# A change to a kernel

A Trainium2 kernel in Tile. Each change is traced through the code before it is run; then its result is given, and at the end why.

## The reference

~~~python
import numpy as np
import jax
import jax.numpy as jnp
def _softmax(x, axis=-1):
    return jax.nn.softmax(x, axis=axis)
def _gelu(x):
    return jax.nn.gelu(x, approximate=True)
def _silu(x):
    return jax.nn.silu(x)
def _sigmoid(x):
    return jax.nn.sigmoid(x)
def _layernorm(x, axis=-1, eps=1e-05):
    m = jnp.mean(x, axis=axis, keepdims=True)
    v = jnp.var(x, axis=axis, keepdims=True)
    return (x - m) / jnp.sqrt(v + eps)
def _scatter_add(tgt, idx, src, axis=0):
    return tgt.at[idx].add(src)
def _segment_sum(src, seg, n):
    return jax.ops.segment_sum(src, seg, n)
kernel_name = 'mk_seq_postln_d1_jaxref_r4_66ff6c'
def setup_inputs(seed: int=0):
    np.random.seed(seed)
    _w = jnp.asarray
    def _L0_attn_setup():
        import jax, jax.numpy as jnp
        import numpy as np
        HID = 512
        H = 16
        QLR = 384
        KVLR = 128
        DN = 128
        DR = 64
        DV = 128
        DQ = DN + DR
        B = 2
        S = 512
        THETA = 10000.0
        EPS = 1e-06
        def rms_norm(x, w, eps=EPS):
            x32 = x.astype(jnp.float32)
            var = jnp.mean(x32 * x32, axis=-1, keepdims=True)
            return (w * (x32 * jax.lax.rsqrt(var + eps))).astype(x.dtype)
        def rotate_half(x):
            x1, x2 = jnp.split(x, 2, axis=-1)
            return jnp.concatenate((-x2, x1), axis=-1)
        def rope_tables(seq_len, dim, base=THETA):
            inv_freq = 1.0 / base ** (jnp.arange(0, dim, 2, dtype=jnp.float32) / dim)
            t = jnp.arange(seq_len, dtype=jnp.float32)
            freqs = jnp.outer(t, inv_freq)
            emb = jnp.concatenate((freqs, freqs), -1)
            return (jnp.cos(emb), jnp.sin(emb))
        key = jax.random.key(seed)
        ks = jax.random.split(key, 8)
        sd = lambda fan_in: 1.0 / np.sqrt(fan_in)
        return {'hidden_states': jax.random.normal(ks[0], (B, S, HID), jnp.float32), 'w_qa': jax.random.normal(ks[1], (QLR, HID), jnp.float32) * sd(HID), 'q_a_ln_w': jnp.ones((QLR,), jnp.float32), 'w_qb': jax.random.normal(ks[2], (H * DQ, QLR), jnp.float32) * sd(QLR), 'w_kva': jax.random.normal(ks[3], (KVLR + DR, HID), jnp.float32) * sd(HID), 'kv_a_ln_w': jnp.ones((KVLR,), jnp.float32), 'w_kvb': jax.random.normal(ks[4], (H * (DN + DV), KVLR), jnp.float32) * sd(KVLR), 'w_o': jax.random.normal(ks[5], (HID, H * DV), jnp.float32) * sd(H * DV)}
    _L0_attn_in = _L0_attn_setup()
    def _L0_ffn_setup():
        import jax, jax.numpy as jnp
        import numpy as np
        key = jax.random.key(seed)
        k1, k2, k3, k4 = jax.random.split(key, 4)
        B, S, D_IN, D_OUT = (4, 1024, 512, 512)
        x = jax.random.normal(k1, (B, S, D_IN), dtype=jnp.float32)
        weight = jax.random.normal(k2, (D_OUT, D_IN), dtype=jnp.float32) * 0.02
        scale_weight = jax.random.uniform(k3, (D_OUT,), dtype=jnp.float32, minval=0.5, maxval=1.5)
        bias = jax.random.normal(k4, (D_OUT,), dtype=jnp.float32) * 0.02
        return {'x': x, 'weight': weight, 'scale_weight': scale_weight, 'bias': bias}
    _L0_ffn_in = _L0_ffn_setup()
    _d = {'L0_attn_hidden_states': _L0_attn_in['hidden_states'], 'L0_attn_w_qa': _L0_attn_in['w_qa'], 'L0_attn_q_a_ln_w': _L0_attn_in['q_a_ln_w'], 'L0_attn_w_qb': _L0_attn_in['w_qb'], 'L0_attn_w_kva': _L0_attn_in['w_kva'], 'L0_attn_kv_a_ln_w': _L0_attn_in['kv_a_ln_w'], 'L0_attn_w_kvb': _L0_attn_in['w_kvb'], 'L0_attn_w_o': _L0_attn_in['w_o'], 'L0_ffn_weight': _L0_ffn_in['weight'], 'L0_ffn_scale_weight': _L0_ffn_in['scale_weight'], 'L0_ffn_bias': _L0_ffn_in['bias']}
    _x0 = _d['L0_attn_hidden_states']
    _d['L0_attn_hidden_states'] = jax.random.normal(jax.random.fold_in(jax.random.key(seed), 1), (1, 2048, 512), dtype=_x0.dtype)
    del _x0
    return _d
def reference(L0_attn_hidden_states, L0_attn_w_qa, L0_attn_q_a_ln_w, L0_attn_w_qb, L0_attn_w_kva, L0_attn_kv_a_ln_w, L0_attn_w_kvb, L0_attn_w_o, L0_ffn_weight, L0_ffn_scale_weight, L0_ffn_bias):
    def _L0_attn_ref(hidden_states, w_qa, q_a_ln_w, w_qb, w_kva, kv_a_ln_w, w_kvb, w_o):
        import jax, jax.numpy as jnp
        import numpy as np
        HID = 512
        H = 16
        QLR = 384
        KVLR = 128
        DN = 128
        DR = 64
        DV = 128
        DQ = DN + DR
        B = 2
        S = 512
        THETA = 10000.0
        EPS = 1e-06
        def rms_norm(x, w, eps=EPS):
            x32 = x.astype(jnp.float32)
            var = jnp.mean(x32 * x32, axis=-1, keepdims=True)
            return (w * (x32 * jax.lax.rsqrt(var + eps))).astype(x.dtype)
        def rotate_half(x):
            x1, x2 = jnp.split(x, 2, axis=-1)
            return jnp.concatenate((-x2, x1), axis=-1)
        def rope_tables(seq_len, dim, base=THETA):
            inv_freq = 1.0 / base ** (jnp.arange(0, dim, 2, dtype=jnp.float32) / dim)
            t = jnp.arange(seq_len, dtype=jnp.float32)
            freqs = jnp.outer(t, inv_freq)
            emb = jnp.concatenate((freqs, freqs), -1)
            return (jnp.cos(emb), jnp.sin(emb))
        b, s, _ = hidden_states.shape
        scale = DQ ** (-0.5)
        cos, sin = rope_tables(s, DR)
        cq = rms_norm(hidden_states @ w_qa.T, q_a_ln_w)
        q = (cq @ w_qb.T).reshape(b, s, H, DQ).transpose(0, 2, 1, 3)
        q_nope, q_pe = (q[..., :DN], q[..., DN:])
        q_pe = q_pe * cos + rotate_half(q_pe) * sin
        ckv = hidden_states @ w_kva.T
        k_pe = ckv[..., KVLR:].reshape(b, s, 1, DR).transpose(0, 2, 1, 3)
        k_pe = k_pe * cos + rotate_half(k_pe) * sin
        ckv_l = rms_norm(ckv[..., :KVLR], kv_a_ln_w)
        kv = (ckv_l @ w_kvb.T).reshape(b, s, H, DN + DV).transpose(0, 2, 1, 3)
        k_nope, v = (kv[..., :DN], kv[..., DN:])
        q_full = jnp.concatenate([q_nope, q_pe], axis=-1)
        k_full = jnp.concatenate([k_nope, jnp.broadcast_to(k_pe, (b, H, s, DR))], axis=-1)
        scores = jnp.einsum('bhqd,bhkd->bhqk', q_full, k_full) * scale
        causal = jnp.triu(jnp.ones((s, s), dtype=bool), k=1)
        scores = jnp.where(causal, -jnp.inf, scores)
        attn = jax.nn.softmax(scores.astype(jnp.float32), axis=-1).astype(q_full.dtype)
        out = jnp.einsum('bhqk,bhkd->bhqd', attn, v)
        out = out.transpose(0, 2, 1, 3).reshape(b, s, H * DV)
        return out @ w_o.T
    def _L0_ffn_ref(x, weight, scale_weight, bias):
        import jax, jax.numpy as jnp
        import numpy as np
        w = weight * scale_weight[:, None]
        out = jnp.einsum('bsi,oi->bso', x, w) + bias
        return out
    x = L0_attn_hidden_states
    x = _layernorm(x + _L0_attn_ref(x, L0_attn_w_qa, L0_attn_q_a_ln_w, L0_attn_w_qb, L0_attn_w_kva, L0_attn_kv_a_ln_w, L0_attn_w_kvb, L0_attn_w_o), axis=-1)
    x = _layernorm(x + _L0_ffn_ref(x, L0_ffn_weight, L0_ffn_scale_weight, L0_ffn_bias), axis=-1)
    return x
_drawn_inputs = setup_inputs
def setup_inputs(seed=0):
    import zlib
    import numpy as np
    out = dict(_drawn_inputs(seed))
    spreads = {'L0_attn_q_a_ln_w': (1.0, 0.6), 'L0_attn_kv_a_ln_w': (1.0, 0.2)}
    factors = {'L0_ffn_bias': 3.389}
    for name, (base, spread) in spreads.items():
        noise = np.random.default_rng([zlib.crc32(name.encode()), seed]).standard_normal(out[name].shape)
        drawn = base * np.exp(spread * noise) if base else spread * noise
        out[name] = jnp.asarray(drawn.astype(out[name].dtype))
    for name, factor in factors.items():
        out[name] = (out[name] * factor).astype(out[name].dtype)
    return out
~~~

## The kernel

This version passes the check below. Parts that the changes do not touch are left out, as marked.

~~~python
import math
from contextlib import ExitStack
import concourse.bass as bass
import concourse.tile as tile
from concourse import mybir
from concourse._compat import with_exitstack
from concourse.masks import make_identity
F16 = mybir.dt.float16
BF16 = mybir.dt.bfloat16
F32 = mybir.dt.float32
F32R = mybir.dt.float32r
AF = mybir.ActivationFunctionType
ALU = mybir.AluOpType
AX = mybir.AxisListType
PSUM = bass.MemoryType.PSUM
DRAM = bass.MemoryType.DRAM
P = 128
S = 2048
HID = 512
H = 16
LT = 3
KT = 4
NB = 4
QB = 512
NPAIR = H // 2
SM_SCALE = 192 ** -0.5
V_UP = 1024.0
# ... lines 28 to 41 left out
def mla_block(ctx: ExitStack, tc: tile.TileContext, a, out):
    nc = tc.nc
    dram = ctx.enter_context(tc.tile_pool(name="dram", bufs=1, space=DRAM))
    const = ctx.enter_context(tc.tile_pool(name="const", bufs=1))
    small = ctx.enter_context(tc.tile_pool(name="small", bufs=6))
    def move(queue, dst, src):
        queue.dma_start(dst.bitcast(F32), src.bitcast(F32))
    def split(ps, h, l, scale=None):
        if scale is None:
            nc.scalar.activation(h, ps, AF.Copy)
            nc.vector.tensor_tensor(l, ps, h.bitcast(F32), ALU.subtract)
        else:
            nc.scalar.activation(h, ps, AF.Copy, scale=scale)
            nc.vector.scalar_tensor_tensor(l, ps, scale, h.bitcast(F32), ALU.mult, ALU.subtract)
    cq_d = [dram.tile([P, 2, LT, QB], F32R, name=f"cq_d{b}") for b in range(NB)]
# ... lines 57 to 63 stand in the diff
    nc.vector.tensor_copy(identb, ident)
    maskb = const.tile([P, P], BF16, name="maskb")
    nc.gpsimd.dma_start(maskb, a["mask"])
    ones = const.tile([P, 1], F32, name="ones")
    nc.vector.memset(ones, 1.0)
    nhalf = const.tile([P, 4], F32, name="nhalf")
    nc.vector.memset(nhalf, -0.5)
    qln = const.tile([P, LT], F32, name="qln")
    nc.scalar.dma_start(qln, a["qln"])
    kvln = const.tile([P, 1], F32, name="kvln")
    nc.scalar.dma_start(kvln, a["kvln"])
# ... lines 75 to 151 stand in the diff
                for x_, w_ in ((xh, wkv[0]), (xh, wkv[1]), (xl, wkv[0])):
                    nc.tensor.matmul(ps[:, :256], x_[:, kt, cols], w_[:, kt, :], start=n == 0, stop=n == 11)
                    n += 1
# ... lines 155 to 185 stand in the diff
                    nc.tensor.matmul(
# ... lines 187 to 224 stand in the diff
                    nc.tensor.matmul(
                        ps, w[:, i, lt, x * P : (x + 1) * P], cq[:, k, lt, :], start=n == 0, stop=n == 8
                    )
                    n += 1
            for k in range(2):
                nc.vector.tensor_tensor(prod[:, k, x, :], ps, cs[:, k ^ x, :], ALU.mult)
            yield
# ... lines 232 to 257 stand in the diff
                    nc.tensor.matmul(
                        ps, w[:, i, lt, j * P : (j + 1) * P], cq[:, k, lt, :], start=n == 0, stop=n == 8
                    )
                    n += 1
            split(ps, qn[:, 0, j, :], qn[:, 1, j, :], kvln)
            if j == 1:
                state["qn", b, p] = qn
            yield
# ... lines 266 to 274 stand in the diff
        pe = state["pe", b, p // 2]
        qh, ql = qn[:, 0, j, qs], qn[:, 1, j, qs]
        qp = pe[:, 2 * (p % 2) + j, qs]
        ops = [(qh, Kn, 0), (qh, Kn, 1), (ql, Kn, 0), (qp, Kp, 0), (qp, Kp, 1)]
        n = 0
        for lhs, K, i in ops:
            nc.tensor.matmul(ps[:, :w], lhs, K[:, i, c0 : c0 + w], start=n == 0, stop=n == 4)
# ... lines 282 to 288 stand in the diff
        nt = len(cks)
# ... lines 290 to 296 stand in the diff
                score(ps[:, ci, :], c0, w, b, p, j, qt, d if 0 <= d < w else None)
            v = ps[:, : len(ck), :w]
            nc.vector.tensor_reduce(neg[:, ti : ti + 1], v, axis=AX.XY, op=ALU.max, negate=True)
            tiles.append((v, ck[0][0], len(ck), w))
        bias = small.tile([P, 1], F32, tag="bias", name="bias")
        if nt == 1:
            nc.vector.tensor_scalar(bias, neg[:, 0:1], r, None, ALU.mult)
        else:
            nc.vector.tensor_scalar(bias, neg[:, 0:1], neg[:, 1:2], r, ALU.min, ALU.mult)
        pr = pool.tile([P, nk], F32, tag="pr", name=f"pr{b}_{p}_{qt}_{j}")
        sums = small.tile([P, 2], F32, tag="sums", name="sums")
        for ti, (v, c0, n, w) in enumerate(tiles):
            nc.scalar.activation(
                pr[:, c0 : c0 + n * w].rearrange("p (a c) -> p a c", a=n),
# ... lines 311 to 313 left out
                scale=r,
                accum_out=sums[:, ti : ti + 1],
            )
        inv = small.tile([P, 1], F32, tag="inv", name="inv")
        if nt == 1:
            nc.vector.tensor_scalar(inv, sums[:, 0:1], 1.0 / P_UP, None, ALU.mult)
# ... lines 320 to 337 stand in the diff
        nc.vector.tensor_reduce(neg, ps[:, :, :nk], axis=AX.X, op=ALU.max, negate=True)
        bias = small.tile([P, 2], F32, tag="bias", name="bias")
        nc.vector.tensor_scalar(bias, neg, r, None, ALU.mult)
        pr = pool.tile([P, 2, nk], F32, tag="pr", name=f"pr{b}_{p}_{qt}")
        sums = small.tile([P, 2], F32, tag="sums", name="sums")
        for j in range(2):
            nc.scalar.activation(
                pr[:, j, :], ps[:, j, :nk], AF.Exp, bias=bias[:, j : j + 1], scale=r, accum_out=sums[:, j : j + 1]
            )
# ... lines 347 to 352 stand in the diff
            nc.scalar.activation(hl[:, j, 0, :], pr[:, j, :], AF.Copy, scale=iv)
            nc.vector.scalar_tensor_tensor(hl[:, j, 1, :], pr[:, j, :], iv, hl[:, j, 0, :], ALU.mult, ALU.subtract)
        nc.sync.dma_start_transpose(
# ... lines 356 to 376 stand in the diff
            try:
                next(fillers[0])
                n -= 1
            except StopIteration:
                fillers.pop(0)
# ... lines 382 to 462 stand in the diff
    def layer_norm(dst, src):
        st = small.tile([P, 6], F32, tag="bn", name="bn")
        nc.vector.bn_stats(st, src)
        mv = small.tile([P, 2], F32, tag="mv", name="mv")
        nc.vector.bn_aggr(mv, st)
# ... lines 468 to 521 stand in the diff
    wqa = np.asarray(i["L0_attn_w_qa"])
    wqb = np.asarray(i["L0_attn_w_qb"]).reshape(H, 192, LT * P)
    wkva = np.asarray(i["L0_attn_w_kva"])
    wkvb = np.asarray(i["L0_attn_w_kvb"]).reshape(H, 256, P)
    wo = np.asarray(i["L0_attn_w_o"])
    d = {}
    d["x"] = x.reshape(S // P, P, HID)
    d["xT"] = x.T.reshape(KT, P, 2 * NB, 256).transpose(2, 1, 0, 3)
    pe = wkva[P:]
    w = np.concatenate([wkva[:P], pe, pe[32:], pe[:32]], 0)
    d["wkv"] = w.T.reshape(KT, P, 256).transpose(1, 0, 2)
# ... lines 533 to 536 left out
    wpe = wqb[:, P:].reshape(4, 4, 2, 32, LT, P)
# ... lines 538 to 549 left out
    csq = np.stack([np.tile(cos.T, (4, 1)), np.tile(sin.T, (4, 1))], 1)
    d["csq"] = csq.reshape(P, 2, NB, QB).transpose(2, 0, 1, 3)
    csk = np.stack([np.concatenate([cos, cos], 1), np.concatenate([-sin, sin], 1)], 1)
    d["csk"] = csk.reshape(2 * NB, 2, P, 2, 64).transpose(0, 2, 1, 3, 4)
    d["mask"] = np.triu(np.full((P, P), NEG, f32), 1)
    return {k: np.ascontiguousarray(v) for k, v in d.items()}
def kernel(**inputs):
    import concourse.bacc as bacc
    from concourse.bass_utils import run_bass_kernel_spmd
    arrays = _layout(inputs)
    nc = bacc.Bacc("TRN2", target_bir_lowering=False, num_devices=1)
    args = {
        k: nc.dram_tensor(f"in_{k}_dram", v.shape, mybir.dt.from_np(v.dtype), kind="ExternalInput").ap()
# ... lines 563 to 569 stand in the diff
~~~

## The check

Each version is built for the chip and then run in the instruction-level simulator with its race detector on. The run must end, and the outputs must be finite and agree with the reference within bounds. A version can fail by a data race, a semaphore race, a deadlock, NaN or inf, wrong values, a read of memory that it has not written, or a refusal by the build. The simulator fills memory that was never written with NaN and refuses most reads of bytes that still belong to an earlier tile. Tile gives a tile its slot at its first write; tiles of one tag take their slots in the order in which the code first writes them, while other ready work may be reordered; a deadlock over slots is found when the kernel is built.

## Change 1, to the kernel above

~~~diff
--- before.py
+++ after.py
@@ -57,7 +57,8 @@
     wq_d = [dram.tile([P, 2, LT, 512], F32R, name=f"wq_d{g}") for g in range(4)]
     wpe_d = [dram.tile([P, 2, LT, 256], F32R, name=f"wpe_d{g}") for g in range(4)]
     wvo_d = [dram.tile([P, 2, 2, HID], F32R, name=f"wvo_d{p}") for p in range(NPAIR)]
-    ot_d = [dram.tile([P, H, P], F32, name=f"ot_d{t}") for t in range(S // P)]
+    pe_d = [dram.tile([2, 2, P, QB], F32R, name=f"pe_d{g}") for g in range(2)]
+    ot_d = [[dram.tile([P, 4, 256], F32, name=f"ot_d{b}_{p}") for p in range(NPAIR)] for b in range(NB)]
     ident = const.tile([P, P], F32, name="ident")
     make_identity(nc, ident)
     identb = const.tile([P, P], BF16, name="identb")
@@ -75,77 +76,90 @@
     kvln_o = const.tile([P, 1], F32, name="kvln_o")
     nc.vector.tensor_scalar_mul(kvln_o, kvln, 1.0 / (V_UP * P_UP))
     rq = const.tile([P, S // P], F32, name="rq")
-    ctx_b = ctx.enter_context(ExitStack())
-    kv = ctx_b.enter_context(tc.tile_pool(name="kv", bufs=1))
+    ctx_kv = ctx.enter_context(ExitStack())
+    kv = ctx_kv.enter_context(tc.tile_pool(name="kv", bufs=1))
     Kn = kv.tile([P, 2, S], F32R, name="Kn")
     Kp = kv.tile([P, 2, S], F32R, name="Kp")
     V = [kv.tile([P, 2, 4, P], F16, name=f"V{b}") for b in range(NB)]
-    blk = ctx_b.enter_context(tc.tile_pool(name="blk", bufs=1))
-    ps_s = ctx_b.enter_context(tc.tile_pool(name="ps_s", bufs=3, space=PSUM))
-    ps_m = ctx_b.enter_context(tc.tile_pool(name="ps_m", bufs=2, space=PSUM))
-    ctx_a = ExitStack()
+    blk = ctx.enter_context(tc.tile_pool(name="blk", bufs=2, side="right"))
+    ctx_p = ctx.enter_context(ExitStack())
+    prj = ctx_p.enter_context(tc.tile_pool(name="prj", bufs=1, side="right"))
+    psum = {}
+    ctx_a = ctx.enter_context(ExitStack())
+    psum["m"] = ctx_a.enter_context(tc.tile_pool(name="ps_m0", bufs=4, space=PSUM, side="right"))
+    psum["s"] = ctx_a.enter_context(tc.tile_pool(name="ps_s0", bufs=2, space=PSUM))
     blk0 = ctx_a.enter_context(tc.tile_pool(name="blk0", bufs=2))
     pa = ctx_a.enter_context(tc.tile_pool(name="pa", bufs=1))
     pa2 = ctx_a.enter_context(tc.tile_pool(name="pa2", bufs=2))
-    def load_split(src, shape, name, queue, pieces):
-        h = pa.tile(shape, F32R, name=f"{name}_h")
-        l = pa.tile(shape, F32R, name=f"{name}_l")
-        for i in range(pieces):
-            raw = pa2.tile([P] + list(shape[2:]), F32, tag="wraw", name=f"{name}_raw{i}")
-            queue.dma_start(raw, src[:, i])
-            split(raw, h[:, i], l[:, i])
+    def load_split(src, n, name, queue, step):
+        h = pa.tile([P, KT, n], F32R, name=f"{name}_h")
+        l = pa.tile([P, KT, n], F32R, name=f"{name}_l")
+        for i in range(0, KT, step):
+            raw = pa2.tile([P, step, n], F32, tag="wraw", name=f"{name}_raw{i}", bufs=3)
+            queue.dma_start(raw, src[:, i : i + step])
+            split(raw, h[:, i : i + step], l[:, i : i + step])
         return h, l
-    def weights_q(g):
+    def weights_q(g, direct=None):
         wk = pa.tile([P, 4, P], F32, tag="wk", name=f"wk{g}")
         nc.sync.dma_start(wk, a["wk"][:, 4 * g : 4 * g + 4])
         for lt in range(LT):
             sc = qln[:, lt : lt + 1]
-            raw = pa2.tile([P, 4, P], F32, tag="wraw", name=f"wqb{g}_{lt}")
+            raw = pa2.tile([P, 4, P], F32, tag="wraw", name=f"wqb{g}_{lt}", bufs=3)
             nc.sync.dma_start(raw, a["wqb"][g, :, lt])
-            ps = ps_m.tile([P, 512], F32, tag="m", name=f"ps_wq{g}_{lt}")
+            ps = psum["m"].tile([P, 512], F32, tag="m", name=f"ps_wq{g}_{lt}")
             for j in range(4):
                 nc.tensor.matmul(ps[:, j * P : (j + 1) * P], raw[:, j, :], wk[:, j, :], start=True, stop=True)
             st = pa2.tile([P, 2, 512], F32R, tag="st", name=f"wst{g}_{lt}")
-            split(ps, st[:, 0], st[:, 1], sc)
-            move(nc.gpsimd, wq_d[g][:, :, lt], st)
+            if direct is None:
+                split(ps, st[:, 0], st[:, 1], sc)
+                move(nc.sync, wq_d[g][:, :, lt], st)
+            else:
+                to = direct[0][:, :, lt]
+                split(ps[:, :256], to[:, 0], to[:, 1], sc)
+                split(ps[:, 256:], st[:, 0, 256:], st[:, 1, 256:], sc)
+                move(nc.sync, wq_d[g][:, :, lt, :256], to)
+                move(nc.sync, wq_d[g][:, :, lt, 256:], st[:, :, 256:])
             yield
         for lt in range(LT):
             sc = qln[:, lt : lt + 1]
-            raw = pa2.tile([P, 256], F32, tag="wraw", name=f"rpe{g}_{lt}")
+            raw = pa2.tile([P, 256], F32, tag="wraw", name=f"rpe{g}_{lt}", bufs=3)
             nc.sync.dma_start(raw, a["wpe"][:, lt, g])
-            st = pa2.tile([P, 2, 256], F32R, tag="st", name=f"wpst{g}_{lt}")
-            split(raw, st[:, 0], st[:, 1], sc)
-            move(nc.gpsimd, wpe_d[g][:, :, lt], st)
+            if direct is None:
+                to = pa2.tile([P, 2, 256], F32R, tag="st", name=f"wpst{g}_{lt}")
+            else:
+                to = direct[1][:, :, lt]
+            split(raw, to[:, 0], to[:, 1], sc)
+            move(nc.sync, wpe_d[g][:, :, lt], to)
     def weights_o(h):
         wv = pa.tile([P, P], F32, tag="wv", name=f"wv{h}")
         nc.sync.dma_start(wv, a["wv"][:, h])
-        wo = pa2.tile([P, HID], F32, tag="wraw", name=f"wo{h}")
+        wo = pa2.tile([P, HID], F32, tag="wraw", name=f"wo{h}", bufs=3)
         nc.sync.dma_start(wo, a["wo"][:, h])
-        ps = ps_m.tile([P, 512], F32, tag="m", name=f"ps_wo{h}")
+        ps = psum["m"].tile([P, 512], F32, tag="m", name=f"ps_wo{h}")
         nc.tensor.matmul(ps, wv, wo, start=True, stop=True)
         st = pa2.tile([P, 2, HID], F32R, tag="st", name=f"wost{h}")
         split(ps, st[:, 0], st[:, 1], kvln_o)
-        move(nc.gpsimd, wvo_d[h // 2][:, :, h % 2], st)
+        move(nc.sync, wvo_d[h // 2][:, :, h % 2], st)
         yield
     def rsqrt(dst, ms, n, eps):
         t = small.tile([P, 4], F32, tag="rs", name="rs_t")
         nc.gpsimd.tensor_scalar_add(t[:, :n], ms, eps)
         nc.gpsimd.tensor_tensor(dst, t[:, :n], nhalf[:, :n], ALU.pow)
-    def project_x(hb, wkv, wqa):
+    def project_x(hb, wkv, wqa, direct=None):
         b, o = hb // 2, (hb % 2) * 256
         half = slice(o, o + 256)
-        xh = pa.tile([P, KT, 256], F32R, tag="xh", name=f"xh{hb}")
-        xl = pa.tile([P, KT, 256], F32R, tag="xl", name=f"xl{hb}")
-        for kt in range(KT):
-            xr = pa2.tile([P, 256], F32, tag="xr", name=f"xr{hb}_{kt}")
-            nc.sync.dma_start(xr, a["xT"][hb, :, kt])
-            split(xr, xh[:, kt, :], xl[:, kt, :])
+        xh = pa2.tile([P, KT, 256], F32R, tag="xh", name=f"xh{hb}")
+        xl = pa2.tile([P, KT, 256], F32R, tag="xl", name=f"xl{hb}")
+        for kt in range(0, KT, 2):
+            xr = pa2.tile([P, 2, 256], F32, tag="wraw", name=f"xr{hb}_{kt}", bufs=3)
+            nc.sync.dma_start(xr, a["xT"][hb, :, kt : kt + 2])
+            split(xr, xh[:, kt : kt + 2], xl[:, kt : kt + 2])
         csk = pa.tile([P, 2, 2, 64], F32, tag="csk", name=f"csk{hb}")
         nc.sync.dma_start(csk, a["csk"][hb])
         yield
-        pt = ps_m.tile([P, 2, 2, P], F32, tag="m", name=f"ps_kt{hb}")
+        flip = []
         for i in range(2):
-            ps = ps_m.tile([P, 512], F32, tag="m", name=f"ps_kv{hb}_{i}")
+            ps = psum["m"].tile([P, 512], F32, tag="m", name=f"ps_kv{hb}_{i}")
             cols = slice(i * P, (i + 1) * P)
             n = 0
             for kt in range(KT):
@@ -155,31 +169,27 @@
             junk = pa2.tile([P, P], F32, tag="junk", name="junk")
             ms = small.tile([P, 1], F32, tag="ms", name="ms")
             nc.scalar.activation(junk, ps[:, :P], AF.Square, scale=P ** -0.5, accum_out=ms)
-            rk = small.tile([P, 2], F32, tag="rk", name="rk")
-            rsqrt(rk[:, 0:1], ms, 1, 1e-6)
-            nc.gpsimd.tensor_scalar_mul(rk[:, 1:2], rk[:, 0:1], V_UP)
-            t = 2 * (hb % 2) + i
-            vh, vl = V[b][:, 0, t, :], V[b][:, 1, t, :]
-            nc.scalar.activation(vh, ps[:, :P], AF.Copy, scale=rk[:, 1:2])
-            nc.vector.scalar_tensor_tensor(vl, ps[:, :P], rk[:, 1:2], vh, ALU.mult, ALU.subtract)
-            nk = pa2.tile([P, P], F32, tag="nk", name="nk")
-            nc.vector.tensor_scalar(nk, ps[:, :P], rk[:, 0:1], None, ALU.mult)
             rot = pa2.tile([P, 2, 64], F32, tag="rot", name="rot")
             nc.vector.tensor_tensor(
                 rot, ps[:, P:256].rearrange("p (a d) -> p a d", a=2), csk[:, i], ALU.mult
             )
+            rk = small.tile([P, 2], F32, tag="rk", name="rk")
+            rsqrt(rk[:, 0:1], ms, 1, 1e-6)
+            nk = pa2.tile([P, P], F32, tag="nk", name="nk")
+            nc.vector.tensor_scalar(nk, ps[:, :P], rk[:, 0:1], None, ALU.mult)
             kp = pa2.tile([P, 2, 64], F32, tag="kp", name="kp")
             for d in range(2):
                 nc.gpsimd.tensor_tensor(kp[:, d, :], rot[:, 0, :], rot[:, 1, :], ALU.add)
-            nc.tensor.transpose(pt[:, 0, i, :], nk, ident)
-            nc.tensor.transpose(pt[:, 1, i, :], kp.rearrange("p a d -> p (a d)"), ident)
+            t = 2 * (hb % 2) + i
+            vh, vl = V[b][:, 0, t, :], V[b][:, 1, t, :]
+            nc.scalar.activation(vh, nk, AF.Copy, scale=V_UP)
+            nc.vector.scalar_tensor_tensor(vl, nk, V_UP, vh, ALU.mult, ALU.subtract)
+            flip.append((nk, kp))
+            query_norms()
             yield
-        cols = slice(hb * 256, (hb + 1) * 256)
-        for k_, K in ((0, Kn), (1, Kp)):
-            split(pt[:, k_].rearrange("p a c -> p (a c)"), K[:, 0, cols], K[:, 1, cols])
-        acc = pa.tile([P, 256], F32, tag="acc", name=f"acc{hb}")
+        acc = pa2.tile([P, 256], F32, tag="acc", name=f"acc{hb}")
         for lt in range(LT):
-            ps = ps_m.tile([P, 512], F32, tag="m", name=f"ps_cq{hb}_{lt}")
+            ps = psum["m"].tile([P, 512], F32, tag="m", name=f"ps_cq{hb}_{lt}")
             n = 0
             for kt in range(KT):
                 for w_, x_ in ((wqa[0], xh), (wqa[0], xl), (wqa[1], xh)):
@@ -187,38 +197,54 @@
                         ps[:, :256], w_[:, kt, lt * P : (lt + 1) * P], x_[:, kt, :], start=n == 0, stop=n == 11
                     )
                     n += 1
-            st = pa2.tile([P, 2, 256], F32R, tag="st", name=f"cqst{hb}_{lt}")
-            split(ps[:, :256], st[:, 0], st[:, 1])
-            move(nc.gpsimd, cq_d[b][:, :, lt, half], st)
-            sq = pa2.tile([P, 256], F32, tag="sq", name=f"sq{hb}_{lt}")
-            sq = acc if lt == 0 else sq
+            if direct is None:
+                st = pa2.tile([P, 2, 256], F32R, tag="st", name=f"cqst{hb}_{lt}")
+                split(ps[:, :256], st[:, 0], st[:, 1])
+                move(nc.sync, cq_d[b][:, :, lt, half], st)
+            else:
+                split(ps[:, :256], direct[:, 0, lt, half], direct[:, 1, lt, half])
+            sq = pa2.tile([P, 256], F32, tag="sq", name=f"sq{hb}_{lt}") if lt else acc
             nc.scalar.activation(sq, ps[:, :256], AF.Square, scale=(LT * P) ** -0.5)
             if lt:
                 nc.gpsimd.tensor_tensor(acc, acc, sq, ALU.add)
+            if lt == 1:
+                pt = psum["m"].tile([P, 2, 2, P], F32, tag="m", name=f"ps_kt{hb}")
+                for i, (nk, kp) in enumerate(flip):
+                    nc.tensor.transpose(pt[:, 0, i, :], nk, ident)
+                    nc.tensor.transpose(pt[:, 1, i, :], kp.rearrange("p a d -> p (a d)"), ident)
+                cols = slice(hb * 256, (hb + 1) * 256)
+                for k_, K in ((0, Kn), (1, Kp)):
+                    split(pt[:, k_].rearrange("p a c -> p (a c)"), K[:, 0, cols], K[:, 1, cols])
             yield
-        ps = ps_m.tile([P, 512], F32, tag="m", name=f"ps_rq{hb}")
-        for t in range(2):
-            nc.tensor.matmul(ps[:, t : t + 1], acc[:, t * P : (t + 1) * P], ones, start=True, stop=True)
-        msq = small.tile([P, 2], F32, tag="msq", name="msq")
-        nc.vector.tensor_copy(msq, ps[:, :2])
-        rc = rq[:, 2 * hb : 2 * hb + 2]
-        rsqrt(rc, msq, 2, 1e-6)
-        nc.gpsimd.tensor_scalar_mul(rc, rc, SM_SCALE)
-        yield
+        norms.append((hb, acc))
+    norms = []
+    def query_norms():
+        while norms:
+            hb, acc = norms.pop()
+            ps = psum["m"].tile([P, 512], F32, tag="m", name=f"ps_rq{hb}")
+            for t in range(2):
+                nc.tensor.matmul(ps[:, t : t + 1], acc[:, t * P : (t + 1) * P], ones, start=True, stop=True)
+            msq = small.tile([P, 2], F32, tag="msq", name="msq")
+            nc.vector.tensor_copy(msq, ps[:, :2])
+            rc = rq[:, 2 * hb : 2 * hb + 2]
+            rsqrt(rc, msq, 2, 1e-6)
+            nc.gpsimd.tensor_scalar_mul(rc, rc, SM_SCALE)
     state = {}
     def load_block(b):
-        cq = blk.tile([P, 2, LT, QB], F32R, tag="cq", name=f"cq{b}")
-        move(nc.scalar, cq, cq_d[b])
-        cs = blk.tile([P, 2, QB], F32, tag="cs", name=f"cs{b}")
-        nc.scalar.dma_start(cs, a["csq"][b])
+        cq = prj.tile([P, 2, LT, QB], F32R, tag="cq", name=f"cq{b}")
+        if b:
+            move(nc.gpsimd, cq, cq_d[b])
+        cs = prj.tile([P, 2, QB], F32, tag="cs", name=f"cs{b}")
+        nc.gpsimd.dma_start(cs, a["csq"][b])
         state["cq"], state["cs"] = cq, cs
-    def project_pe(b, g):
-        w = blk.tile([P, 2, LT, 256], F32R, tag="wpe", name=f"wpe{b}_{g}")
-        move(nc.gpsimd, w, wpe_d[g])
+    def project_pe(b, g, direct=None):
+        w = prj.tile([P, 2, LT, 256], F32R, tag="wpe", name=f"wpe{b}_{g}") if direct is None else direct
+        if direct is None:
+            move(nc.gpsimd, w, wpe_d[g])
         cq, cs = state["cq"], state["cs"]
-        prod = blk.tile([P, 2, 2, QB], F32, tag="prod", name=f"prod{b}_{g}")
+        prod = prj.tile([P, 2, 2, QB], F32, tag="prod", name=f"prod{b}_{g}")
         for x in range(2):
-            ps = ps_m.tile([P, QB], F32, tag="m", name=f"ps_pe{b}_{g}_{x}")
+            ps = psum["m"].tile([P, QB], F32, tag="m", name=f"ps_pe{b}_{g}_{x}")
             n = 0
             for lt in range(LT):
                 for i, k in ((0, 0), (0, 1), (1, 0)):
@@ -232,26 +258,38 @@
         rp, tp = prod[:, 0], prod[:, 1]
         nc.gpsimd.tensor_tensor(rp[:, 0, :], rp[:, 0, :], rp[:, 1, :], ALU.subtract)
         nc.gpsimd.tensor_tensor(rp[:, 1, :], tp[:, 0, :], tp[:, 1, :], ALU.add)
-        ph = blk.tile([P, 2, QB], F32R, tag="ph", name=f"ph{b}_{g}")
+        ph = prj.tile([P, 2, QB], F32R, tag="ph", name=f"ph{b}_{g}")
         pl = tp.bitcast(F32R)
         nc.scalar.activation(ph, rp, AF.Copy)
         nc.vector.tensor_tensor(pl, rp, ph.bitcast(F32), ALU.subtract)
-        pe = blk.tile([P, 4, QB], F32R, tag="pe", name=f"pe{b}_{g}", bufs=2)
-        for j in range(4):
+        pe = blk.tile([P, 4, QB], F32R, tag="pe", name=f"pe{b}_{g}")
+        if direct is not None:
+            for j in range(4):
+                for i in range(2):
+                    for x in range(2):
+                        r0 = 64 * i + 32 * x
+                        move((nc.scalar, nc.sync)[x], pe[r0 : r0 + 32, j, :], (ph, pl)[i][32 * j : 32 * j + 32, x, :])
+        else:
+            for i, src in enumerate((ph, pl)):
+                move(nc.gpsimd, pe_d[g % 2][i].rearrange("x p n -> p x n"), src)
             for i in range(2):
                 for x in range(2):
                     r0 = 64 * i + 32 * x
-                    move(nc.scalar, pe[r0 : r0 + 32, j, :], (ph, pl)[i][32 * j : 32 * j + 32, x, :])
+                    move(
+                        nc.gpsimd,
+                        pe[r0 : r0 + 32],
+                        pe_d[g % 2][i, x].rearrange("(j r) n -> r j n", j=4),
+                    )
         state["pe", b, g] = pe
-        yield
-    def project_nope(b, p):
-        w = blk.tile([P, 2, LT, 256], F32R, tag="wq", name=f"wq{b}_{p}")
+    def project_nope(b, p, direct=None):
+        w = prj.tile([P, 2, LT, 256], F32R, tag="wq", name=f"wq{b}_{p}") if direct is None else direct
         c0 = (p % 2) * 256
-        move(nc.gpsimd, w, wq_d[p // 2][:, :, :, c0 : c0 + 256])
+        if direct is None:
+            move(nc.gpsimd, w, wq_d[p // 2][:, :, :, c0 : c0 + 256])
         cq = state["cq"]
-        qn = blk.tile([P, 2, 2, QB], F32R, tag="qn", name=f"qn{b}_{p}", bufs=2)
+        qn = blk.tile([P, 2, 2, QB], F32R, tag="qn", name=f"qn{b}_{p}")
         for j in range(2):
-            ps = ps_m.tile([P, QB], F32, tag="m", name=f"ps_qn{b}_{p}_{j}")
+            ps = psum["m"].tile([P, QB], F32, tag="m", name=f"ps_qn{b}_{p}_{j}")
             n = 0
             for lt in range(LT):
                 for i, k in ((0, 0), (0, 1), (1, 0)):
@@ -266,9 +304,9 @@
     def project(b, p):
         if p == 0:
             load_block(b)
-        yield from project_nope(b, p)
         if p % 2 == 0:
             yield from project_pe(b, p // 2)
+        yield from project_nope(b, p)
     def score(ps, c0, w, b, p, j, qt, masked):
         qs = slice(qt * P, (qt + 1) * P)
         qn = state["qn", b, p]
@@ -282,7 +320,7 @@
             if n == 1 and masked is not None:
                 nc.tensor.matmul(ps[:, masked : masked + P], identb, maskb, start=False, stop=False)
             n += 1
-    def softmax_head(pool, b, p, j, qt, nk, PT):
+    def head_scores(pool, b, p, j, qt, nk):
         t = 4 * b + qt
         r = rq[:, t : t + 1]
         cks = chunks(nk)
@@ -290,7 +328,7 @@
         neg = small.tile([P, 2], F32, tag="neg", name="neg")
         tiles = []
         for ti, ck in enumerate(cks):
-            ps = ps_s.tile([P, 2, 512], F32, tag="s", name=f"s{b}_{p}_{qt}_{j}_{ti}")
+            ps = psum["s"].tile([P, 2, 512], F32, tag="s", name=f"s{b}_{p}_{qt}_{j}_{ti}")
             w = ck[0][1]
             for ci, (c0, w) in enumerate(ck):
                 d = nk - P - c0
@@ -320,18 +358,23 @@
         else:
             nc.vector.tensor_scalar(inv, sums[:, 0:1], sums[:, 1:2], 1.0 / P_UP, ALU.add, ALU.mult)
         nc.vector.reciprocal(inv, inv)
+        return pr, inv
+    def head_probs(pool, b, p, j, qt, nk, PT, pr, inv):
         hl = pool.tile([P, 2, nk], F16, tag="hl", name=f"hl{b}_{p}_{qt}_{j}")
-        nc.scalar.activation(hl[:, 0, :], pr, AF.Copy, scale=inv)
-        nc.vector.scalar_tensor_tensor(hl[:, 1, :], pr, inv, hl[:, 0, :], ALU.mult, ALU.subtract)
+        step = nk if nk <= 1024 else nk // 2
+        for c in range(0, nk, step):
+            s = slice(c, c + step)
+            nc.scalar.activation(hl[:, 0, s], pr[:, s], AF.Copy, scale=inv)
+            nc.vector.scalar_tensor_tensor(hl[:, 1, s], pr[:, s], inv, hl[:, 0, s], ALU.mult, ALU.subtract)
         n2 = 2 * nk
         nc.sync.dma_start_transpose(
             PT[:, j * n2 : (j + 1) * n2].rearrange("p (k q) -> p k q", q=P), hl.rearrange("p a c -> p (a c)")
         )
-    def softmax_pair(pool, b, p, qt, nk, PT):
+    def pair_scores(pool, b, p, qt, nk):
         t = 4 * b + qt
         r = rq[:, t : t + 1]
         w = max(nk, 256)
-        ps = ps_s.tile([P, 2, 512], F32, tag="s", name=f"s{b}_{p}_{qt}")
+        ps = psum["s"].tile([P, 2, 512], F32, tag="s", name=f"s{b}_{p}_{qt}")
         for j in range(2):
             score(ps[:, j, :], 0, w, b, p, j, qt, nk - P)
         neg = small.tile([P, 2], F32, tag="neg", name="neg")
@@ -347,6 +390,8 @@
         inv = small.tile([P, 2], F32, tag="inv", name="inv")
         nc.vector.tensor_scalar(inv, sums, 1.0 / P_UP, None, ALU.mult)
         nc.vector.reciprocal(inv, inv)
+        return pr, inv
+    def pair_probs(pool, b, p, qt, nk, PT, pr, inv):
         hl = pool.tile([P, 2, 2, nk], F16, tag="hl", name=f"hl{b}_{p}_{qt}")
         for j in range(2):
             iv = inv[:, j : j + 1]
@@ -356,21 +401,23 @@
             PT[:, : 4 * nk].rearrange("p (k q) -> p k q", q=P), hl.rearrange("p j a c -> p (j a c)")
         )
     def values(b, p, qt, nk, PT):
-        t = 4 * b + qt
         kts = nk // P
         v = PT[:, : 4 * nk].rearrange("p (j a k q) -> p j a k q", j=2, a=2, k=kts)
-        ps = ps_m.tile([P, 512], F32, tag="m", name=f"o{b}_{p}_{qt}")
+        ps = psum["m"].tile([P, 512], F32, tag="m", name=f"o{b}_{p}_{qt}")
         n = 0
         for k in range(kts):
+            if k == kts // 2:
+                yield
             vt = V[k // 4]
             for i, l in ((0, 0), (0, 1), (1, 0)):
                 nc.tensor.matmul(
                     ps[:, :256], vt[:, i, k % 4, :], v[:, :, l, k, :], start=n == 0, stop=n == 3 * kts - 1
                 )
                 n += 1
-        ot = blk.tile([P, 256], F32, tag="ot", name=f"ot{b}_{p}_{qt}", bufs=2)
+        ot = blk.tile([P, 256], F32, tag="ot", name=f"ot{b}_{p}_{qt}")
         nc.scalar.activation(ot, ps[:, :256], AF.Copy)
-        nc.gpsimd.dma_start(ot_d[t][:, 2 * p : 2 * p + 2, :].rearrange("p h q -> p (h q)"), ot)
+        nc.gpsimd.dma_start(ot_d[b][p][:, qt, :], ot)
+        yield
     fillers = []
     def fill(n=1):
         while n > 0 and fillers:
@@ -382,81 +429,129 @@
     def drain():
         while fillers:
             fill()
-    for _ in weights_q(0):
+    load_block(0)
+    wpe0 = prj.tile([P, 2, LT, 256], F32R, tag="wpe", name="wpe0_0")
+    wq0 = prj.tile([P, 2, LT, 256], F32R, tag="wq", name="wq0_0")
+    wkv = load_split(a["wkv"], 256, "wkv", nc.sync, 2)
+    wqa = load_split(a["wqa"], LT * P, "wqa", nc.sync, 1)
+    for hb in range(2):
+        for _ in project_x(hb, wkv, wqa, state["cq"]):
+            pass
+    for _ in weights_q(0, (wq0, wpe0)):
         pass
-    wkv = load_split(a["wkv"], [P, KT, 256], "wkv", nc.sync, KT)
-    wqa = load_split(a["wqa"], [P, KT, LT * P], "wqa", nc.sync, KT)
-    for hb in range(2):
-        for _ in project_x(hb, wkv, wqa):
-            pass
-    for _ in project(0, 0):
+    query_norms()
+    for _ in project_nope(0, 0, wq0):
         pass
-    extra = [weights_q(1)]
-    for i in range(6):
-        extra.append(project_x(i + 2, wkv, wqa))
-        if i in (1, 3):
-            extra.append(weights_q(2 + i // 2))
-    extra += [weights_o(h) for h in range(H)]
-    def extra_gen():
-        for e in extra:
-            yield from e
-    eg = extra_gen()
-    pending = []
-    def units(pool, b):
+    for _ in project_pe(0, 0, wpe0):
+        pass
+    def rest_of_x():
+        for i in range(2, 8):
+            yield from project_x(i, wkv, wqa)
+        query_norms()
+    def rest_of_w():
+        for g in range(1, 4):
+            yield from weights_q(g)
+        for h in range(H):
+            yield from weights_o(h)
+    side = [rest_of_x(), rest_of_w()]
+    probs, vals = [], []
+    def flush(q, n):
+        while len(q) > n:
+            q.pop(0)()
+    def units(pool, ring, b):
+        lag = min(ring.shape[1] // (2048 * (b + 1)) - 1, 3)
+        def later(f, *args):
+            return lambda: f(*args)
         for p in range(NPAIR):
             if p + 1 < NPAIR:
-                nxt = project(b, p + 1)
+                fillers.append(project(b, p + 1))
             elif b + 1 < NB:
-                nxt = project(b + 1, 0)
-            else:
-                nxt = iter(())
-            fillers.append(nxt)
+                fillers.append(project(b + 1, 0))
+            if b == NB - 1 and p == NPAIR - 1:
+                ctx_p.close()
+                state["pcr"] = ctx.enter_context(tc.tile_pool(name="pcr", bufs=2, side="right", reuse_waits="tile"))
             for qt in range(4):
                 nk = (4 * b + qt + 1) * P
-                PT = pool.tile([P, 4 * nk], F16, tag="PT", name=f"PT{b}_{p}_{qt}", bufs=3)
+                s0 = room(4 * nk, ring.shape[1])
+                PT = ring[:, s0 : s0 + 4 * nk]
+                vg = values(b, p, qt, nk, PT)
                 if nk <= 512:
-                    softmax_pair(pool, b, p, qt, nk, PT)
+                    pi = pair_scores(pool, b, p, qt, nk)
+                    flush(probs, 0)
+                    probs.append(later(pair_probs, pool, b, p, qt, nk, PT, *pi))
+                    fill()
+                    if b == 0:
+                        next(side[0], None)
+                        next(side[1], None)
+                        if qt % 2:
+                            next(side[0], None)
+                    run_values(lag)
+                    run_values(lag)
                 else:
                     for j in range(2):
-                        softmax_head(pool, b, p, j, qt, nk, PT)
-                fill()
-                if b == 0:
-                    for _ in range(2):
-                        next(eg, None)
-                if len(pending) >= 1:
-                    values(*pending.pop(0))
-                pending.append((b, p, qt, nk, PT))
+                        pi = head_scores(pool, b, p, j, qt, nk)
+                        flush(probs, 0)
+                        probs.append(later(head_probs, pool, b, p, j, qt, nk, PT, *pi))
+                        if j:
+                            fill()
+                        run_values(lag)
+                vals.append([vg, 0, s0, s0 + 4 * nk])
             drain()
-    units(blk0, 0)
-    for _ in eg:
-        pass
-    while pending:
-        values(*pending.pop(0))
+    def run_values(depth):
+        for _ in range(1 + max(0, len(vals) - depth)):
+            if len(vals) >= depth:
+                next(vals[0][0])
+                vals[0][1] += 1
+                if vals[0][1] == 2:
+                    vals.pop(0)
+    def room(n, size):
+        while True:
+            for c in [v[3] for v in vals[::-1]] + [0]:
+                if c + n <= size and all(c + n <= v[2] or c >= v[3] for v in vals):
+                    return c
+            flush(probs, 0)
+            run_values(1)
+    def finish():
+        flush(probs, 0)
+        while vals:
+            run_values(1)
+    ring0 = pa.tile([P, 3 * 2048], F16, name="ring0")
+    units(blk0, ring0, 0)
+    for g in side:
+        for _ in g:
+            pass
+    finish()
     ctx_a.close()
-    ctx_m = ExitStack()
-    blk13 = ctx_m.enter_context(tc.tile_pool(name="blk13", bufs=2))
-    for b in range(1, NB):
-        units(blk13, b)
-    while pending:
-        values(*pending.pop(0))
+    ctx_m = ctx.enter_context(ExitStack())
+    psum["m"] = ctx_m.enter_context(tc.tile_pool(name="ps_m", bufs=2, space=PSUM, side="right", reuse_waits="tile"))
+    ctx_s = ctx.enter_context(ExitStack())
+    psum["s"] = ctx_s.enter_context(tc.tile_pool(name="ps_s", bufs=3, space=PSUM, reuse_waits="tile"))
+    blk13 = ctx_m.enter_context(tc.tile_pool(name="blk13", bufs=2, reuse_waits="tile"))
+    ring = blk13.tile([P, 12 * 2048], F16, name="ring", bufs=1)
+    with tc.manual_schedule(engines={mybir.EngineType.PE}):
+        for b in range(1, NB):
+            units(blk13, ring, b)
+    pcr = state["pcr"]
+    wvo = [pcr.tile([P, 2, 2, HID], F32R, name=f"wvo{p}", bufs=1) for p in range(2)]
+    for p in range(2):
+        move(nc.gpsimd, wvo[p], wvo_d[p])
+    ctx_s.close()
+    ps_a = ctx.enter_context(tc.tile_pool(name="ps_a", bufs=4, space=PSUM, reuse_waits="tile"))
+    finish()
     ctx_m.close()
-    ctx_b.close()
-    pc = ctx.enter_context(tc.tile_pool(name="pc", bufs=1))
-    pc2 = ctx.enter_context(tc.tile_pool(name="pc2", bufs=2))
-    ps_a = ctx.enter_context(tc.tile_pool(name="ps_a", bufs=4, space=PSUM))
-    ps_f = ctx.enter_context(tc.tile_pool(name="ps_f", bufs=2, space=PSUM))
-    wvo = []
-    for p in range(NPAIR):
-        w = pc.tile([P, 2, 2, HID], F32R, name=f"wvo{p}")
-        move(nc.scalar if p % 2 else nc.gpsimd, w, wvo_d[p])
-        wvo.append(w)
+    ctx_kv.close()
+    ps_f = ctx.enter_context(tc.tile_pool(name="ps_f", bufs=2, space=PSUM, reuse_waits="tile"))
+    pc = ctx.enter_context(tc.tile_pool(name="pc", bufs=1, reuse_waits="tile"))
+    for p in range(2, NPAIR):
+        wvo.append(pc.tile([P, 2, 2, HID], F32R, name=f"wvo{p}"))
+        move((nc.gpsimd, nc.scalar)[p % 2], wvo[p], wvo_d[p])
     fsc = pc.tile([P, HID], F32, name="fsc")
-    nc.scalar.dma_start(fsc, a["fsc"].partition_broadcast(P))
+    nc.gpsimd.dma_start(fsc, a["fsc"].partition_broadcast(P))
     fb = pc.tile([P, HID], F32, name="fb")
-    nc.scalar.dma_start(fb, a["fb"].partition_broadcast(P))
+    nc.gpsimd.dma_start(fb, a["fb"].partition_broadcast(P))
     fw = pc.tile([P, 2, KT, HID], F32R, name="fw")
-    for kt in range(KT):
-        raw = pc2.tile([P, HID], F32, tag="fraw", name=f"fraw{kt}")
+    def load_fw(kt):
+        raw = pc.tile([P, HID], F32, tag="xb", name=f"fraw{kt}", bufs=2)
         nc.scalar.dma_start(raw, a["fw"][:, kt])
         nc.vector.tensor_tensor(raw, raw, fsc, ALU.mult)
         split(raw, fw[:, 0, kt, :], fw[:, 1, kt, :])
@@ -468,54 +563,80 @@
         r = small.tile([P, 1], F32, tag="lnr", name="lnr")
         rsqrt(r, mv[:, 1:2], 1, 1e-5)
         nc.vector.tensor_scalar(dst, src, mv[:, 0:1], r, ALU.subtract, ALU.mult)
-    def out_proj(t):
-        o = pc2.tile([P, H, P], F32, tag="o", name=f"o{t}")
-        nc.sync.dma_start(o, ot_d[t])
-        x = pc2.tile([P, HID], F32, tag="x", name=f"x{t}")
-        nc.sync.dma_start(x, a["x"][t])
-        o_h = pc2.tile([P, H, P], F32R, tag="oh", name=f"oh{t}")
-        o_l = pc2.tile([P, H, P], F32R, tag="ol", name=f"ol{t}")
-        for q in range(2):
-            s = slice(8 * q, 8 * q + 8)
-            split(o[:, s], o_h[:, s], o_l[:, s])
-        ps = ps_a.tile([P, HID], F32, tag="acc", name=f"acc{t}")
-        n = 0
-        for h in range(H):
-            w = wvo[h // 2]
-            for l, i in ((o_h, 0), (o_h, 1), (o_l, 0)):
-                nc.tensor.matmul(ps, l[:, h, :], w[:, i, h % 2, :], start=n == 0, stop=n == 3 * H - 1)
-                n += 1
-        y = pc2.tile([P, HID], F32, tag="y", name=f"y{t}")
-        nc.vector.tensor_tensor(y, ps, x, ALU.add)
-        x1 = pc2.tile([P, HID], F32, tag="x1", name=f"x1_{t}", bufs=3)
-        layer_norm(x1, y)
+    def latent(b, p, last):
+        o = pcr.tile([P, 4, 256], F32, tag="o", name=f"o{b}_{p}")
+        nc.sync.dma_start(o, ot_d[b][p])
+        if last and p >= 4:
+            oh = pc.tile([P, 4, 256], F32R, name=f"oh{b}_{p}")
+            ol = pc.tile([P, 4, 256], F32R, name=f"ol{b}_{p}")
+        else:
+            oh = pcr.tile([P, 4, 256], F32R, tag="oh", name=f"oh{b}_{p}")
+            ol = pcr.tile([P, 4, 256], F32R, tag="ol", name=f"ol{b}_{p}")
+        split(o, oh, ol)
+        return oh, ol
+    def accumulate(acc, p, t, oh, ol):
+        for j in range(2):
+            c = slice(j * P, (j + 1) * P)
+            for n, (l, i) in enumerate(((oh, 0), (oh, 1), (ol, 0))):
+                nc.tensor.matmul(
+                    acc,
+                    l[:, t, c],
+                    wvo[p][:, i, j, :],
+                    start=p == 0 and j == 0 and n == 0,
+                    stop=p == NPAIR - 1 and j == 1 and n == 2,
+                )
+    def first_norm(b, t, acc):
+        x = pc.tile([P, HID], F32, tag="x", name=f"x{b}_{t}", bufs=3)
+        nc.sync.dma_start(x, a["x"][4 * b + t])
+        x1 = pc.tile([P, HID], F32, tag="x1", name=f"x1_{b}_{t}", bufs=5)
+        nc.vector.tensor_tensor(x, acc, x, ALU.add)
+        layer_norm(x1, x)
         return x1
     def ffn(t, x1):
         pt = ps_f.tile([P, KT, P], F32, tag="tp", name=f"tp{t}")
         for kt in range(KT):
             nc.tensor.transpose(pt[:, kt, :], x1[:, kt * P : (kt + 1) * P], ident)
-        xt = pc2.tile([P, 2, KT, P], F32R, tag="xt", name=f"xt{t}")
+        xt = pc.tile([P, 2, KT, P], F32R, tag="xt", name=f"xt{t}", bufs=2)
         split(pt, xt[:, 0], xt[:, 1])
+        xb = pc.tile([P, HID], F32, tag="xb", name=f"xb{t}", bufs=2)
+        nc.gpsimd.tensor_tensor(xb, x1, fb, ALU.add)
+        yield 1
         ps = ps_f.tile([P, HID], F32, tag="ff", name=f"ff{t}")
         n = 0
         for kt in range(KT):
             for l, i in ((0, 0), (0, 1), (1, 0)):
                 nc.tensor.matmul(ps, xt[:, l, kt, :], fw[:, i, kt, :], start=n == 0, stop=n == 11)
                 n += 1
-        xb = pc2.tile([P, HID], F32, tag="xb", name=f"xb{t}")
-        nc.gpsimd.tensor_tensor(xb, x1, fb, ALU.add)
-        y = pc2.tile([P, HID], F32, tag="y2", name=f"y2_{t}")
-        nc.vector.tensor_tensor(y, ps, xb, ALU.add)
-        z = pc2.tile([P, HID], F32, tag="z", name=f"z{t}")
-        layer_norm(z, y)
-        nc.scalar.dma_start(out[0, t * P : (t + 1) * P, :], z)
-    prev = None
-    for t in range(S // P):
-        x1 = out_proj(t)
-        if prev is not None:
-            ffn(*prev)
-        prev = (t, x1)
-    ffn(*prev)
+        nc.vector.tensor_tensor(xb, ps, xb, ALU.add)
+        layer_norm(xb, xb)
+        nc.scalar.dma_start(out[0, t * P : (t + 1) * P, :], xb)
+    def advance():
+        with tc.high_priority(offset=400):
+            if late and next(late[0], None) is None:
+                late.pop(0)
+    CUT = 2
+    late = []
+    for b in range(NB):
+        last = b == NB - 1
+        accs = [ps_a.tile([P, HID], F32, tag="acc", name=f"acc{b}_{t}") for t in range(4)]
+        for p in range(CUT if last else NPAIR):
+            oh, ol = latent(b, p, last)
+            for t in range(4):
+                accumulate(accs[t], p, t, oh, ol)
+            if b == 0 and p >= 4:
+                load_fw(p - 4)
+            advance()
+        if last:
+            rest = [latent(b, p, True) for p in range(CUT, NPAIR)]
+        for t in range(4):
+            if last:
+                for p in range(CUT, NPAIR):
+                    accumulate(accs[t], p, t, *rest[p - CUT])
+                    if t == 0 or p in (5, 7):
+                        advance()
+            late.append(ffn(4 * b + t, first_norm(b, t, accs[t])))
+    while late:
+        advance()
 def _layout(i):
     import numpy as np
     x = np.asarray(i["L0_attn_hidden_states"])[0]
@@ -563,7 +684,7 @@
         for k, v in arrays.items()
     }
     out = nc.dram_tensor("out_0_dram", (1, S, HID), F32, kind="ExternalOutput").ap()
-    with tile.TileContext(nc) as tc:
+    with tile.TileContext(nc, schedule_with_timeline_sim=True) as tc:
         mla_block(tc, args, out)
     r = run_bass_kernel_spmd(nc, [{f"in_{k}_dram": v for k, v in arrays.items()}], core_ids=[0])
     return r.results[0]["out_0_dram"]
~~~

### Trace

1. Hunks in order.
- DRAM: `pe_d` 2×[2,2,P,512] is new; `ot_d` becomes [b][p] of [P,4,256].
- Pools: `blk` bufs 2, new `prj` bufs 1, phase-A PSUM `ps_m0` 4, `ps_s0` 2; tag `wraw` bufs 3.
- `weights_q`, `project_x`, `project_pe`, `project_nope` gain `direct` targets; K transposes move to `lt == 1`; V comes from `nk`; `query_norms` is deferred.
- Softmax splits into scores and probs; `values` becomes a two-step generator.
- Schedule: `ring0`, `ring`, `room`, `run_values`, `lag`, PE under `manual_schedule`, `pcr`.
- Tail: `latent`, `accumulate`, in-place norm, `advance`, `CUT`.

2. PSUM banks. Phase A is 4 + 2×2 = 8; blocks 1–3 are 2 + 3×2 = 8. After `ctx_s.close()`, `ps_a` 4 + `ps_m` 2 = 6; then `ps_a` 4 + `ps_f` (tp 2, ff 2) = 8. Every phase fits.

3. SBUF in KiB per partition, blocks 1–3.
- kv 40; blk: pe 16, qn 16, ot 2 = 34.
- prj: cq 12, cs 4, wpe 6, prod 8, ph 4, wq 6 = 40.
- blk13: pr 16, hl 16, ring 48 = 80.
- Sum 194, const and small about 3.3. `pcr` (o 8, oh 8, ol 8, wvo 16 = 40) replaces prj's 40.

Phase A: kv, blk, prj 114; blk0 pr 8 + hl 8; pa: wkv 8, wqa 12, wk 2, wv 0.5, csk 1, ring0 12 = 35.5; pa2: wraw 6, st 8, xh 8, xl 8, junk, rot, nk, kp 4, acc 2, sq 2 = 38. Sum 203.5 KiB = 208384 B. Const: ident 512, identb 256, maskb 256, six small tiles ≈ 192; small: eleven tags × 6 × 32 = 2112. Total ≈ 211712 B against ≈ 212992 B, about 1.2 KiB spare.

Tail: pcr 40; pc: wvo 48, fsc, fb 4, fw 16, xb 4, oh/ol p4–7 32, x 6, x1 10, xt 8 = 128. It fits.

4. Direct tiles. `cq0` halves are written by `project_x(0)` and `(1)`. `wq0[:, :, lt]` takes columns 0:256, pair 0, matching `c0 = 0`. `wq_d[0]` gets both halves; `wpe_d[0]` is copied for blocks 1–3. `cq_d[0]` is unwritten and `if b:` skips it. `wq0_1` reuses the single `wq` slot after `wq0`'s readers, all traced earlier. No unwritten read.

5. Is `rq` written in trace order before reading? `query_norms` runs inside `project_x(1)` for hb 0 and after `weights_q(0)` for hb 1, ahead of block 0's reads of columns 0–3. `rest_of_x` ends with it, exhausted before `finish()`. `acc` has 2 slots: acc(hb−1) is consumed before acc(hb) is first written. `nk`, `kp` hold two live tiles in two slots until the `lt == 1` transposes. V = nk·V_UP = ps·rk·V_UP, the same value.

6. `project_pe` yields twice, `project_nope` twice; four `fill()` per pair plus `drain()` finish them. The pe tail runs on the third `next`. Bounce: `pe_d[i][x,p,n]` = src[p,x,n]; the read gives pe[64i+32x+r, j] = src_i[32j+r, x], equal to the old loop. Both rearranges are DRAM-side, and `pe_d` is a pool tile. In block 0 with nk < 256, `score` reads K columns 0:256, written at hb 0.

7. Are probs traced before the values that read PT? Block 0: lag = min(6144//2048 − 1, 3) = 2. Unit u is appended after its step. In unit u+1, `flush(probs, 0)` emits probs(u), then `run_values(2)`. With vals = [u−1, u], two calls finish u−1, leaving length 1. Values(u) starts in u+2. Block 1: 24576//4096 − 1 = 5, lag 3; block 2: 3; block 3: 24576//8192 − 1 = 2. For heads, probs(u, j=1) is flushed at j=0 of u+1, before `run_values`. With lag 2 only u−1 is stepped. At the 2→3 boundary vals has length 3. The next unit sees length 2. All those probs were flushed earlier. `room` and `finish` flush first.

8. Ring overlap. `room` excludes ranges in vals, and every unit with pending probs or values is in vals when the next `room` runs. Block 0 sizes are 512, 1024, 1536, 2048: u0 at 0, u1 at 512, u2 at 1536 (vals u0, u1), u3 at 3072–5120, u4 at 5120–5632. u5 (1024, vals u3, u4): 5632+1024 > 6144, 5120 overlaps, 0 is free as u0, u1 are popped. Block 3, sizes 6656–8192 with up to three live: if nothing fits, `run_values(1)` drains and retries. Reuse is a write after traced reads of one pool tile, which the framework orders.

9. Slot cycle on tag `m` with a half-done `values`. The `ps` tile is first written at k = 0 and held across the yield. Blocks 1–3 have 2 slots. Unit order: j0 `run_values` does the first half (slot A); j1 `fill()` takes one projection tile (slot B), then `run_values` finishes A. One fill step allocates one tile, so two slots suffice. Could a half-done tile span `drain()`? Trace block 3: in u0 `room` pops one unit and leaves X half done, and j0 finishes X: vals [Y, u0]. In u1, `room` may step. Otherwise j0 runs 1 step: Y first half. At j1 length is 2: Y popped. X is finished in u0, before any drain. Even otherwise, each fill tile releases on ScalarE/VectorE reads needing no later PE work, so they cycle through slot B. Block 0, nk = 128: kts//2 = 0, so the yield precedes any write; 4 slots serve side work. `pt` is written and read within one step.

10. `ctx_p.close()` at b = 3, p = 7: `project(3,7)` was drained at the end of p = 6, and no filler follows. `ctx_s.close()` follows the last scores; `finish()` uses `blk13` and `psum["m"]`, still open. `ps_a` opens on the left while `ps_m` is right-sided. `blk13` closes before `kv`; `pcr` stays on the right. Release order is stack-like per side: `ps_f` follows `ps_a`, `pc` follows `kv`'s release. `wvo` in `pcr` uses distinct names with bufs 1.

11. Tail values. `ot` columns are (j, q), since `v[:, :, l, k, :]` is j×128; `l[:, t, c]` with c = j·128 pairs with `wvo[p][:, i, j, :]`. Start at p0/j0/n0, stop at p7; each acc owns a bank. `load_fw` runs p = 4..7 of b = 0, before any ffn, as `late` is empty then. Each ffn needs two advances; eight per block clear four. Last block: 2 advances, then 6 at t = 0, finishing block 2. `x1` has 5 slots: block b's four are written after block b−1's ffns are traced. At t = 1–3 two advances finish ffn(t−1). `rest`: p2, p3 use the two `oh` slots after p0, p1 readers, already traced; p4–7 have their own tiles. `layer_norm(xb, xb)` is exact in-place overlap after the statistics. `xb`: one live at a time.

12. Operands. DMA sources are SBUF or DRAM, bitcast F32 on both sides. The `split` of `pt[:, k_]` puts ScalarE and VectorE on one bank, which the framework serializes. GpSimd touches no PSUM. `hl` halves: nk//2 slices cover nk. The bodies of `chunks` and `P_UP` are left out and unchanged.

13. Weighing. No certain fault follows from the printed lines. The residual risks are phase-A SBUF (about 1.2 KiB margin) and a slot cycle under the manual PE order. The riskiest new access is `ring[:, s0 : s0 + 4 * nk]`, closed by `all(c + n <= v[2] or c >= v[3] for v in vals)` with `flush(probs, 0)` ahead of each values step. The version should pass; a build refusal is the next most likely outcome.

Verdict before the run: it passes the check (chance of passing: 62 in 100).

### Result

The version passed the check.

## Why change 1 passed

A near version gave wrong values:

~~~text
output 0 (1, 2048, 512): relative error 2.094e-02 (under 2e-2 is asked for); farthest at (0, 770, 184): 0.28931379318237305 for 0.6483908891677856
~~~

From that version to this one:

~~~diff
--- before.py
+++ after.py
@@ -460,6 +460,5 @@
             q.pop(0)()
     def units(pool, ring, b):
-        slots = ring.shape[1] // (2048 * (b + 1))
-        lag = min(slots - 1, 3)
+        lag = min(ring.shape[1] // (2048 * (b + 1)) - 1, 3)
         def later(f, *args):
             return lambda: f(*args)
@@ -474,5 +473,5 @@
             for qt in range(4):
                 nk = (4 * b + qt + 1) * P
-                s0 = (4 * p + qt) % slots * 2048 * (b + 1)
+                s0 = room(4 * nk, ring.shape[1])
                 PT = ring[:, s0 : s0 + 4 * nk]
                 vg = values(b, p, qt, nk, PT)
@@ -497,5 +496,5 @@
                             fill()
                         run_values(lag)
-                vals.append([vg, 0])
+                vals.append([vg, 0, s0, s0 + 4 * nk])
             drain()
     def run_values(depth):
@@ -506,4 +505,11 @@
                 if vals[0][1] == 2:
                     vals.pop(0)
+    def room(n, size):
+        while True:
+            for c in [v[3] for v in vals[::-1]] + [0]:
+                if c + n <= size and all(c + n <= v[2] or c >= v[3] for v in vals):
+                    return c
+            flush(probs, 0)
+            run_values(1)
     def finish():
         flush(probs, 0)
~~~

It holds because no unit's `PT` range is rewritten while an earlier unit's `values` still has matmuls to trace. The rule is Tile's: dependencies follow trace order, so a read traced after a later write gets the later data, with no race.

The near version placed `PT` at `(4 * p + qt) % slots * 2048 * (b + 1)`, restarting at 0 in each block, while `vals` carries over between blocks 1, 2 and 3 on one `ring`. Block 1 has 24576//4096 = 6 slots; its second-to-last unit (p = 7, qt = 2) gets 30 % 6 = 0, range 0–3584, and (7, 3) gets 4096–8192. Block 2's first unit starts at 0. Its j = 0 transpose (0–2304) is flushed at j = 1; with lag 3, values(1,7,2) starts only in the next unit and reads block 2's probabilities. Block 1, qt = 2 covers rows 768–895, and the message's farthest point is row 770. Unit (7, 3) is hit too: the j = 1 transpose (2304–4608) and the j = 0 transpose of block 2's second unit (6144–8704) are both traced before its `values` starts.

`room` closes this: `all(c + n <= v[2] or c >= v[3] for v in vals)` refuses any range still pending, and otherwise runs `run_values(1)` until one frees. No chip run is shown.

The trace in hindsight. Step 8 decided it: it named `room`'s exclusion of ranges in vals, which the near version lacks.

Step 11 is false in "`xb`: one live at a time": `xb` of one `ffn` stays live until its `out` DMA completes, while the next `ffn` can write the second of the tag's 2 slots, so two can be live.

Step 12's "bitcast F32 on both sides" holds only for the DMAs issued through `move`; the `F16` `dma_start_transpose` calls and the plain `dma_start` calls have no bitcast. Step 3's margin (about 1.2 KiB spare) rests on approximate sizes for padding and usable SBUF; step 10's "stack-like per side" release was a guess about the builder; step 12 notes `chunks` as left out. The result settles these, and the slot cycle on tag `m` under the manual PE order, for the build and simulator.

To carry over. When one tile is sliced by hand as a ring and its readers are traced with a lag, list the ranges still pending where the slot size or the index restarts (here at each new block `b`), and check that no write to them is traced before those readers.
